# A change to a kernel

A Trainium2 kernel in raw Bass. Each change is traced through the code before it is run; then its result is given, and at the end why.

## The inputs

From the reference program:

~~~python
kernel_name = 'mk_xattn_ffn_d2_seqx_r2_418c9f'
~~~

The reference program's inputs, by name, type and shape:

~~~text
x: float32 [8, 100, 512]
ctx_1024: float32 [8, 722, 512]
L0_xattn_q_w: float32 [512, 512]
L0_xattn_q_b: float32 [512]
L0_xattn_k_w: float32 [512, 512]
L0_xattn_k_b: float32 [512]
L0_xattn_v_w: float32 [512, 512]
L0_xattn_v_b: float32 [512]
L0_xattn_o_w: float32 [512, 512]
L0_xattn_o_b: float32 [512]
L0_ffn_gamma: float32 [512]
L0_ffn_beta: float32 [512]
L0_ffn_Wg: float32 [8, 512]
L0_ffn_bg: float32 [8]
L0_ffn_W1: float32 [8, 2048, 512]
L0_ffn_b1: float32 [8, 2048]
L0_ffn_W2: float32 [8, 512, 2048]
L0_ffn_b2: float32 [8, 512]
L1_xattn_ln_g: float32 [512]
L1_xattn_ln_b: float32 [512]
L1_xattn_Wq: float32 [512, 1024]
L1_xattn_Wkv: float32 [512, 2048]
L1_xattn_Wm: float32 [512, 1024]
L1_xattn_Wo: float32 [1024, 512]
L1_xattn_bo: float32 [512]
L1_ffn_w_router: float32 [8, 512]
L1_ffn_w_gate: float32 [8, 1024, 512]
L1_ffn_w_up: float32 [8, 1024, 512]
L1_ffn_w_down: float32 [8, 512, 1024]
L1_ffn_ln_gamma: float32 [512]
L1_ffn_ln_beta: float32 [512]
~~~

## The kernel

This version passes the check below. Parts that the changes do not touch are left out, as marked.

~~~python
from contextlib import ExitStack
import numpy as np
import concourse.bass as bass
from concourse import mybir
F32 = mybir.dt.float32
F32R = mybir.dt.float32r
I32 = mybir.dt.int32
U32 = mybir.dt.uint32
ALU = mybir.AluOpType
ACT = mybir.ActivationFunctionType
AX = mybir.AxisListType.X
B, T, D, S = 8, 100, 512, 722
DC = D // 128
# ... lines 14 to 18 left out
H1, HD1 = 16, 64
INNER = H1 * HD1
IC = INNER // 128
KEYS = T + S
MB = [(T + 128 * i, min(128, KEYS - T - 128 * i)) for i in range(-(-S // 128))]
KB1 = [(0, T)] + MB
# ... lines 25 to 27 left out
    def __init__(self, eng, sem, first=0):
        self.eng, self.sem, self.first, self.n = eng, sem, first, 0
# ... lines 30 to 37 left out
class Core:
    def __init__(self, nc, ctx, a):
        self.nc, self.ctx, self.a, self.sems = nc, ctx, a, []
        self.ps = ctx.enter_context(nc.psum_tensor("banks", [128, 8, 512], F32))
        self.x = self.sb(ctx, "x_res", [T, B, D])
        self.ident = self.sb(ctx, "ident", [128, 128])
        self.nhalf = self.sb(ctx, "nhalf", [T, B])
        self.st = self.sb(ctx, "stats", [T, B, 6])
# ... lines 46 to 51 left out
    def sb(self, ctx, name, shape, dt=F32):
        return ctx.enter_context(self.nc.sbuf_tensor(name, shape, dt))
    def sem(self, name):
        self.sems.append(self.nc.alloc_semaphore(name=name))
        return self.sems[-1]
# ... lines 57 to 60 left out
def after(eng, sem, n):
    if type(n) is not int or n > 0:
        eng.wait_ge(sem, n)
def bc(ap, n):
    return ap.unsqueeze(len(ap.shape)).broadcast_to(list(ap.shape) + [n])
def aggregate(k, own, st, mv, rs, var_ready, some=range(B)):
# ... lines 67 to 77 left out
def at(tile, b):
    return tile[:, bass.ds(b, 1), :].rearrange("p b d -> p (b d)")
def attention_0(k):
    nc, a, ps = k.nc, k.a, k.ps
    with ExitStack() as c:
# ... lines 83 to 88 left out
        wv, wo = ([k.sb(c, f"a0_{n}_{part}", [128, DC, D], F32R) for part in ("hi", "lo")] for n in ("wv", "wo"))
        ctxT = [k.sb(c, f"a0_ctx{u}", [128, DC, T]) for u in range(2)]
# ... lines 91 to 97 left out
        PT = [k.sb(c, f"a0_PT{u}", [T, H0, T]) for u in range(2)]
        yT = [[k.sb(c, f"a0_y{part}{u}", [128, DC, T], F32R) for part in ("hi", "lo")] for u in range(2)]
        st = k.sb(c, "a0_st", [T, B, 6])
# ... lines 101 to 113 left out
        ctx_in = [k.sem(f"a0_ctx_in{u}") for u in range(2)]
# ... lines 115 to 119 left out
        pt, pts = k.sem("a0_pt_done"), k.sem("a0_pts_done")
        own_v = k.sem("a0_dve_own")
# ... lines 122 to 133 left out
        with nc.Block() as block:
# ... lines 135 to 189 left out
                def turn(b, u, first=False):
                    pe.wait_ge(m["xn"], done(b))
                    if not first:
                        pe.wait_ge(pts, 4 * b - 3)
                    for cc in range(DC):
                        mm = nc.tensor.transpose(ps[:, 6, T * cc:T * cc + T],
                                                 xn[u][:, 128 * cc:128 * cc + 128], k.ident[0:T, 0:T])
                    mm.then_inc(m["t"], 1)
# ... lines 198 to 224 left out
                def scores(b, u, part):
                    if part == 0:
                        pe.wait_ge(m["ks"], done(b))
                        pe.wait_ge(m["nm"], b + AHEAD)
                    for g in (2 * part, 2 * part + 1):
                        mm = nc.tensor.matmul(ps[0:T, g, 0:4 * T], qT[u][:, g, :],
                                              kD[u][:, g, :, :].rearrange("p h t -> p (h t)"),
                                              start=True, stop=True)
                    if part == 1:
                        mm.then_inc(m["s"], 1)
# ... lines 235 to 247 left out
                def attended(b, u, last):
                    pe.wait_ge(m["vs"], done(b))
                    if not last:
                        pe.wait_ge(m["ks"], done(b + 1))
                    for g in range(4):
                        pe.wait_ge(pts, 4 * b + g + 3)
                        for h in range(4 * g, 4 * g + 4):
                            mm = nc.tensor.matmul(ps[HD0 * (h % 4):HD0 * (h % 4) + HD0, 4, T * g:T * g + T],
                                                  v[u][:, HD0 * h:HD0 * h + HD0], PT[u][:, h, :],
                                                  start=True, stop=True)
                    mm.then_inc(m["y"], 1)
                def output(b, u, last):
                    pe.wait_ge(m["ys"], done(b))
                    if not last:
                        pe.wait_ge(m["vs"], done(b + 1))
                    pe.wait_ge(wl_done, 2)
                    split_product(yT[u], wo).then_inc(m["o"], 1)
# ... lines 265 to 270 left out
                def step(n, u, last):
                    projections(n, u)
                    turn_probabilities(n - 1, 1 - u, False)
                    scores(n, u, 0)
                    attended(n - 1, 1 - u, False)
                    scores(n, u, 1)
                    if not last:
                        turn(n + 1, 1 - u)
                    output(n - 1, 1 - u, False)
# ... lines 280 to 285 left out
            def _(dve):
# ... lines 287 to 308 left out
                def keys(b, u):
                    dve.wait_ge(m["kk"], done(b))
                    for r in range(4):
                        q = slice(32 * r, 32 * r + 32)
                        ins = nc.vector.tensor_tensor(kD[u][q, :, r, :],
                                                      ps[q, 4, 0:DC * T].rearrange("p (c t) -> p c t", c=DC),
                                                      bc(kb[q, :], T), ALU.add)
                    ins.then_inc(m["ks"], 1)
                def values(b, u):
                    dve.wait_ge(m["v"], done(b))
                    nc.vector.tensor_tensor(v[u][:], ps[0:T, 5, :], vb[:], ALU.add).then_inc(m["vs"], 1)
# ... lines 320 to 332 left out
                def highest(b, u, own, last=False):
                    dve.wait_ge(m["s"], done(b))
                    sc = ps[0:T, 0:4, 0:4 * T].rearrange("p g (h t) -> p g h t", h=4)
# ... lines 336 to 345 left out
                def normalise(b, u, own):
                    dve.wait_ge(m["e"], done(b))
                    own.link(nc.vector.reciprocal(rinv[:], sums[u][:]))
                    nc.vector.tensor_tensor(P[u][:], P[u][:], bc(rinv[:], T), ALU.mult).then_inc(m["p"], 1)
                def add_output(b, own):
                    dve.wait_ge(m["o"], done(b))
                    xb = at(k.x, b)
                    own.link(nc.vector.tensor_tensor(xb, xb, ps[0:T, 5, :], ALU.add))
                    nc.vector.tensor_tensor(xb, xb, ob[:], ALU.add).then_inc(m["os"], 1)
                    dve.wait_ge(m["os"], done(b))
                    nc.vector.bn_stats(at(k.st, b), xb)
# ... lines 357 to 375 left out
                def step(n, u, last):
                    own = Steps(dve, own_v, HEAD + STEP * (n - 1))
                    queries(n, u)
                    normalise(n - 1, 1 - u, own)
                    keys(n, u)
                    values(n, u)
                    if not last:
                        normalise_rows(n + 1, 1 - u)
                        context_low(n + 1, 1 - u)
                    attended_low(n - 1, 1 - u)
                    highest(n, u, own, last)
                    add_output(n - 1, own)
                    assert own.n == STEP
# ... lines 389 to 395 left out
            def _(act):
                act.sem_inc(m["e"], AHEAD)
                act.sem_inc(m["yh"], AHEAD)
                act.sem_inc(m["ch"], AHEAD)
# ... lines 400 to 427 left out
                def step(n, u, last):
                    if not last:
                        context_high(n + 1, 1 - u)
                    copy_turned(n - 1, 1 - u)
                    exponents(n, u)
                over_batches(act.Fori, head, step, copy_turned)
def route(k, layer, rows):
    nc, a, ps = k.nc, k.a, k.ps
    L = f"r{layer}_"
    with ExitStack() as c:
# ... lines 438 to 453 left out
        before = k.sb(c, L + "before", [T, B + 1, E])
# ... lines 455 to 466 left out
        both = k.sem(L + "both_norms")
        own_v, own_p, started = k.sem(L + "dve_own"), k.sem(L + "pool_own"), k.sem(L + "first_passes")
# ... lines 469 to 631 left out
def experts(k, layer, rows_in, s1=None):
    nc, a, ps = k.nc, k.a, k.ps
    L = f"e{layer}_"
    gated = layer == 1
    FG = 2 if gated else 4
    NB = 4 * FG
    ups = ["wgate", "wup"] if gated else ["w1"]
    CH = len(ups) + 1
    OUT = CH - 1
# ... lines 641 to 644 left out
    with ExitStack() as c:
# ... lines 646 to 662 left out
        c_in, x_in, ahead = k.sem(L + "c_in"), k.sem(L + "x_in"), k.sem(L + "ahead")
# ... lines 664 to 677 left out
        with nc.Block() as block:
            @block.sync
            def _(sp):
# ... lines 681 to 689 left out
                def load(j, e, chunks):
                    for g, i in chunks:
                        q = g * CH + i
                        src = a[ups[i] if i < OUT else f"wout{layer}"][bass.ds(e * FG + g, 1)]
# ... lines 694 to 697 left out
                first = expert(0)
# ... lines 699 to 730 left out
            def _(pe):
# ... lines 732 to 735 left out
                def turn(j):
                    pe.wait_ge(x_in, j * 16 + 16)
                    pe.wait_ge(xf_v, j + 1)
                    pe.wait_ge(xf_a, j + 1)
                    for s in range(2):
                        for cc in range(DC):
                            mm = nc.tensor.transpose(ps[:, 6 + s, 128 * cc:128 * cc + 128],
                                                     xs[:, s, 128 * cc:128 * cc + 128], k.ident[:])
                    mm.then_inc(t_done, 1)
                turn(0)
                with pe.Fori(0, n) as j:
                    for kb in range(NB + LAG):
                        if kb < NB:
# ... lines 749 to 752 left out
                            cut = slice(128 * (kb % 4), 128 * (kb % 4) + 128)
                            for i in range(len(ups)):
                                if kb % 4 == 0:
                                    pe.wait_ge(lo_done, Q * j + Q + g * CH + i + 1)
                                bank = 2 * i + kb % 2 if gated else kb % 4
                                wh, wl = hi[g % 2][i], lo[g % 2][i]
                                terms = [(w, x, cc) for cc in range(DC) for w, x in ((wh, xh), (wh, xl), (wl, xh))]
# ... lines 760 to 765 left out
                        if kb >= LAG:
# ... lines 767 to 774 left out
                            for s in range(2):
                                cut = slice(128 * s, 128 * s + 128)
# ... lines 777 to 895 left out
def combine(k, layer):
    nc, a, ps = k.nc, k.a, k.ps
    L = f"c{layer}_"
    EARLY = B - 2
    with ExitStack() as c:
# ... lines 901 to 911 left out
        wt, wc = k.sem(L + "turned"), k.sem(L + "dT_ready")
        dr, added = k.sem(L + "diagonals"), k.sem(L + "added")
        own_v = k.sem(L + "dve_own")
        fin, stored = k.sem(L + "out_ready"), k.sem(L + "stored")
        va, ri = k.sem(L + "variance"), k.sem(L + "rstd")
        with nc.Block() as block:
# ... lines 918 to 955 left out
            def _(dve):
# ... lines 957 to 978 left out
                else:
# ... lines 980 to 982 left out
                    for part in (slice(0, EARLY), slice(EARLY, B)):
# ... lines 984 to 991 left out
                        nc.vector.tensor_scalar(rs[:, part], mv[:, part, 1], EPS, None, ALU.add).then_inc(va, 1)
                    for b in range(B):
                        dve.wait_ge(ri, 1 if b < EARLY else 2)
                        nc.vector.scalar_tensor_tensor(out=k.x[:, b, :], in0=z[:, b, :], scalar=rs[:, b:b + 1],
                                                       in1=k.x[:, b, :], op0=ALU.mult, op1=ALU.add).then_inc(fin, 1)
class Attention1:
    AHEAD = 2
    def __init__(self, k, ctx):
        nc = k.nc
        self.q = nc.dram_tensor("own_q", (B, 128, IC, T), F32, kind="Internal").ap()
        self.kk = nc.dram_tensor("own_k", (B, 128, IC, T), F32, kind="Internal").ap()
        self.v = nc.dram_tensor("own_v", (B, T, INNER), F32, kind="Internal").ap()
        self.wo = k.sb(ctx, "a1_wo", [128, IC, D])
        self.gam = k.sb(ctx, "a1_gam", [128, DC])
# ... lines 1006 to 1012 stand in the diff
    def chunk(a, n):
        w, first = [(a["Wq"], 0), (a["Wkv"], 0), (a["Wkv"], INNER), (a["Wm"], 0)][n // 2]
        first += 512 * (n % 2)
        return w[:, first:first + 512].rearrange("(c p) n -> p c n", p=128)
def project(k, s1):
    nc, a, ps = k.nc, k.a, k.ps
    N = 4 * T
    with ExitStack() as c:
        CHUNKS = 8
        later = [k.sb(c, f"p_raw{n}", [128, DC, 512]) for n in range(4)]
        raw = [s1.ahead(n) if n < s1.AHEAD else later[n % 4][:] for n in range(CHUNKS)]
# ... lines 1024 to 1034 left out
        va, ri, own_v = k.sem("p_variance"), k.sem("p_rstd"), k.sem("p_dve_own")
        xn_r, t_done = k.sem("p_xn_ready"), k.sem("p_transposed")
        xf_v, ctx_in = k.sem("p_xf_dve"), k.sem("p_ctx_in")
# ... lines 1038 to 1040 left out
        pj, st_a, st_v = k.sem("p_projected"), k.sem("p_staged_act"), k.sem("p_staged_dve")
        st_out, st_free = k.sem("p_stored"), k.sem("p_stage_free")
        v_st, v_out = [k.sem(f"p_v_staged{u}") for u in range(2)], [k.sem(f"p_v_stored{u}") for u in range(2)]
        def row_bank(b, cc):
            return 4 + 2 * (b % 2) + cc // 2
        def out_of(t, i, half):
            return t[4 * half:4 * half + 4, :, 4 * i:4 * i + 4, :].rearrange("b p m t -> p b (m t)")
        with nc.Block() as block:
            @block.sync
            def _(sp):
                sp.sem_inc(st_free, 2)
                for n in range(s1.AHEAD, CHUNKS):
# ... lines 1053 to 1062 stand in the diff
                for t, n in ((s1.q, 0), (s1.kk, 1)):
                    for i in range(2):
                        for half in range(2):
                            g = 4 * n + 2 * i + half
                            pool.wait_ge(st_a, 2 * g + 2 + 2)
                            pool.wait_ge(st_v, 2 * g + 2 + 2)
                            pool.dma_start(out_of(t, i, half), stage[half][:].rearrange("p b m t -> p b (m t)"))\
                                .then_inc(st_out, 16)
                            pool.wait_ge(st_out, 16 * (g + 1))
                            pool.sem_inc(st_free, 1)
                for n in range(2):
                    for b in range(B):
                        u = b % 2
                        pool.wait_ge(v_st[u], 4 * n + b // 2 + 1)
                        pool.dma_start(s1.v[b][:, 512 * n:512 * n + 512], vst[u][:]).then_inc(v_out[u], 16)
# ... lines 1078 to 1080 left out
            def _(pe):
                pe.sem_inc(pj, 8)
                def turn(b):
                    pe.wait_ge(xn_r, b + 1)
                    if b >= 2:
                        pe.wait_ge(xf_r, b - 1)
                        pe.wait_ge(xf_v, b - 1)
                    for cc in range(DC):
                        mm = nc.tensor.transpose(ps[:, row_bank(b, cc), T * cc:T * cc + T],
                                                 xn[b % 2][:, 128 * cc:128 * cc + 128], k.ident[0:T, 0:T])
                    mm.then_inc(t_done, 1)
                for b in range(5):
                    turn(b)
                for t in range(2):
                    for i in range(2):
                        pe.wait_ge(lo_done, 2 * t + i + 1)
                        for half in range(2):
                            if t == 0 and i == 0:
                                pe.wait_ge(xl_r, 4 * half + 4)
                            for m in range(4):
                                job = 8 * i + 4 * half + m
                                pe.wait_ge(st_v if m % 2 else st_a, 8 * t + job // 2 + 1)
                                terms = [(w, x, cc) for cc in range(DC)
# ... lines 1104 to 1108 left out
                                mm.then_inc(pj, 1)
                                if t == 0 and job < 3:
                                    turn(5 + job)
                for n in range(2):
                    pe.wait_ge(lo_done, 4 + n + 1)
                    for b in range(B):
# ... lines 1115 to 1118 left out
                        terms = [(x, w, cc) for cc in range(DC)
# ... lines 1120 to 1123 left out
                        mm.then_inc(pj, 1)
            def staged_v(eng, copy, u):
                def run(n):
                    for b in range(u, B, 2):
                        eng.wait_ge(pj, 8 + 32 + 8 * n + b + 1)
                        if 4 * n + b // 2 >= 1:
                            eng.wait_ge(v_out[u], 16 * (4 * n + b // 2))
# ... lines 1131 to 1133 left out
            def _(dve):
# ... lines 1135 to 1157 left out
                for b in range(B):
                    if b >= 2:
                        dve.wait_ge(t_done, b - 1)
                    nc.vector.tensor_scalar(xn[b % 2][:], k.x[:, b, :], mv[:, b, 0:1], rs[:, b:b + 1],
                                            ALU.subtract, ALU.mult).then_inc(xn_r, 1)
# ... lines 1163 to 1169 left out
                for t in range(2):
                    for i in range(2):
                        for half in range(2):
                            dve.wait_ge(st_free, 4 * t + 2 * i + half + 1)
                            for m in (1, 3):
                                job = 8 * i + 4 * half + m
                                dve.wait_ge(pj, 16 * t + job + 8 + 1)
# ... lines 1177 to 1191 left out
            def _(act):
                act.sem_inc(st_a, 2)
                nc.scalar.copy(hi[0][:], raw[0]).then_inc(hi_done, 1)
                for b in range(B):
# ... lines 1196 to 1202 left out
                    nc.scalar.copy(xh[:, :, T * b:T * b + T], xf[:, :, T * b:T * b + T]).then_inc(xh_r, 1)
                def high(n, dst):
                    if n >= s1.AHEAD:
                        act.wait_ge(w_in[n], 16)
                    nc.scalar.copy(dst, raw[n]).then_inc(hi_done, 1)
                for t in range(2):
                    for i in range(2):
                        for half in range(2):
                            act.wait_ge(st_free, 4 * t + 2 * i + half + 1)
                            for m in (0, 2):
                                job = 8 * i + 4 * half + m
                                act.wait_ge(pj, 16 * t + job + 8 + 1)
                                nc.scalar.activation(stage[half][:, :, m, :], ps[:, m, 0:N].rearrange("p (b t) -> p b t", t=T),
                                                     ACT.Identity, scale=scale[t]).then_inc(st_a, 1)
                            if half == 0:
                                if i == 0:
                                    act.wait_ge(pj, 16 * t + 8)
                                    high(2 * t + 1, hi[1][:])
                                else:
                                    act.wait_ge(pj, 16 * t + 16)
                                    high(2 * t + 2, hi[0][:])
                run = staged_v(act, nc.scalar.copy, 0)
                act.wait_ge(pj, 8 + 32)
                high(5, hi[1][:])
                high(6, s1.wm[0][:, :, 0:512])
                run(0)
                high(7, s1.wm[0][:, :, 512:1024])
# ... lines 1230 to 1367 stand in the diff
                            r = slice(HD1 * two, HD1 * two + HD1)
                            mm = nc.tensor.matmul(ps[0:T, 2 * two + f, 0:wide], q[s][r, :],
# ... lines 1370 to 1479 stand in the diff
                    nc.vector.tensor_reduce(nmax[:, h:h + 1], two_banks(2 * two)[0:T, 0:KEYS], AX, ALU.max, negate=True)\
                        .then_inc(nm, 1)
                def normalise(p, m, two):
                    h = 2 * m + two
                    dve.wait_ge(ex, 2 * p + two + 1)
                    nc.vector.reciprocal(rinv[:, h:h + 1], sums[:, h:h + 1]).then_inc(ri, 1)
# ... lines 1486 to 1579 stand in the diff
        def routed(layer, s1=None):
            with ExitStack() as c:
                rows = k.sb(c, f"rows{layer}", [T, B, D])
                route(k, layer, rows)
                k.end_stage()
                experts(k, layer, rows, s1)
                k.end_stage()
        attention_0(k)
        k.end_stage()
        with ExitStack() as shared:
            s1 = Attention1(k, shared)
            routed(0, s1)
            combine(k, 0)
            k.end_stage()
            s1.context_weights(k, shared)
# ... lines 1595 to 1632 left out
~~~

## The check

Each version is built for the chip and then run in the instruction-level simulator with its race detector on. The run must end, and the outputs must be finite and agree with the reference within bounds. A version can fail by a data race, a semaphore race, a deadlock, NaN or inf, wrong values, a read of memory that it has not written, or a refusal by the build. The simulator fills memory that was never written with NaN and refuses most reads of bytes that still belong to an earlier tile.

## Change 1, to the kernel above

~~~diff
--- before.py
+++ after.py
@@ -1006,7 +1006,7 @@
         self.bet = k.sb(ctx, "a1_bet", [128, DC])
     def context_weights(self, k, ctx):
         self.wm = [k.sb(ctx, f"a1_wm{n}", [128, DC, INNER], F32R) for n in range(2)]
-        self.craw = [k.sb(ctx, f"a1_craw{u}", [128, DC, 128]) for u in range(3)]
+        self.craw = [k.sb(ctx, f"a1_craw{u}", [128, S]) for u in range(2)]
     def ahead(self, n):
         return self.wo[:, 4 * n:4 * n + 4, :]
     @staticmethod
@@ -1053,10 +1053,9 @@
                     if n >= s1.AHEAD + 4:
                         sp.wait_ge(lo_done, n - 3)
                     sp.dma_start(raw[n], s1.chunk(a, n)).then_inc(w_in[n], 16)
-                for nb in range(3):
-                    sp.dma_start(s1.craw[nb][:], a["ctxT"][0].rearrange("(c p) s -> p c s", p=128)
-                                 [:, :, 128 * nb:128 * nb + 128]).then_inc(ctx_in, 16)
-                sp.wait_ge(ctx_in, 48)
+                for cc in range(2):
+                    sp.dma_start(s1.craw[cc][:], a["ctxT"][0, 128 * cc:128 * cc + 128, :]).then_inc(ctx_in, 16)
+                sp.wait_ge(ctx_in, 32)
             @block.gpsimd
             def _(pool):
                 root(k, pool, rs[:], va, ri, 1)
@@ -1230,138 +1229,125 @@
                 run(1)
 def attend(k, s1):
     nc, a, ps = k.nc, k.a, k.ps
-    NB = len(MB)
-    NV = 2 * NB
-    ORDER = [(0, 0), (1, 0), (0, 1), (1, 1)] + [(nb, g) for nb in range(2, NB) for g in range(2)]
-    FINAL = [max(n for n in range(NV) if ORDER[n][0] == nb) for nb in range(NB)]
-    MIDDLE = {0: 0, 1: 2, 2: 3, 3: 5, 4: 7, 5: 9, 6: 10, 7: 11}
-    END = {0: 1, 2: 4, 3: 6, 4: 8}
-    def between(m, left):
-        return "output" if m == 1 else "values" if left >= 1 and m in END else "attended"
-    SPLIT = {0: (1, 2), 1: (1, 3), 2: (1, 4), 3: (1, 5), 6: (2, 0), 7: (2, 1)}
+    HALF = [(0, 362), (362, S - 362)]
     WIDE = [(0, 512), (512, KEYS - 512)]
     SLOTS = 4
-    assert KEYS - 512 >= 256 and len(MIDDLE) + len(END) == NV
+    PAIRS = B * IC
+    OUTPUT_AT = 1
+    SPLIT_AT = {1 + cc: cc for cc in range(DC)}
     with ExitStack() as c:
-        craw = s1.craw
-        ch = [k.sb(c, f"a1_ch{u}", [128, DC, 128], F32R) for u in range(3)]
-        cl = [k.sb(c, f"a1_cl{u}", [128, DC, 128], F32R) for u in range(3)]
+        craw = s1.craw + [k.sb(c, f"a1_craw{u}", [128, S]) for u in range(2, DC)]
+        ch = [k.sb(c, f"a1_ch{u}", [128, DC, S], F32R) for u in range(2)]
+        cl = [k.sb(c, f"a1_cl{u}", [128, DC, S], F32R) for u in range(2)]
         q = [k.sb(c, f"a1_q{u}", [128, T]) for u in range(SLOTS)]
         kT = [k.sb(c, f"a1_kT{u}", [128, KEYS]) for u in range(SLOTS)]
-        v = [k.sb(c, f"a1_v{u}", [128, len(KB1), INNER]) for u in range(2)]
+        v = [k.sb(c, f"a1_v{u}", [128, len(KB1), 128]) for u in range(SLOTS)]
         P = [k.sb(c, f"a1_P{u}", [T, KEYS]) for u in range(4)]
         PT = [k.sb(c, f"a1_PT{u}", [128, len(KB1), T]) for u in range(4)]
-        yT = k.sb(c, "a1_yT", [128, IC, T])
+        yT = [k.sb(c, f"a1_yT{u}", [128, IC, T]) for u in range(2)]
         bo = k.sb(c, "a1_bo", [T, D])
         nmax = k.sb(c, "a1_nmax", [T, H1])
         sums = k.sb(c, "a1_sums", [T, H1])
         rinv = k.sb(c, "a1_rinv", [T, H1])
-        craw_in = [k.sem(f"a1_craw_in{u}") for u in range(3)]
+        craw_in = [k.sem(f"a1_craw_in{cc}") for cc in range(DC)]
         ch_done, cl_done = k.sem("a1_ch_done"), k.sem("a1_cl_done")
-        qk_in = [k.sem(f"a1_qk_in{u}") for u in range(SLOTS)]
-        v_in = [k.sem(f"a1_v_in{u}") for u in range(2)]
-        val, val_v, val_a = k.sem("a1_values"), k.sem("a1_values_dve"), k.sem("a1_values_act")
-        tk, k_a, k_v = k.sem("a1_keys_turned"), k.sem("a1_keys_act"), k.sem("a1_keys_dve")
+        qk_in = [k.sem(f"a1_qk_in{s}") for s in range(SLOTS)]
+        v_in = [k.sem(f"a1_v_in{s}") for s in range(SLOTS)]
+        pj, k_a, k_v = k.sem("a1_projected"), k.sem("a1_keys_act"), k.sem("a1_keys_dve")
+        vt, v_done = k.sem("a1_values_turned"), k.sem("a1_values_copied")
         sc, nm, ex = k.sem("a1_scores"), k.sem("a1_max"), k.sem("a1_exp")
         ri, pn, pt = k.sem("a1_rinv"), k.sem("a1_prob"), k.sem("a1_prob_turned")
-        pt_v, pt_a = k.sem("a1_probT_dve"), k.sem("a1_probT_act")
+        pt_a, pt_v = k.sem("a1_probT0_act"), k.sem("a1_probT1_dve")
         yd, ys = k.sem("a1_y"), k.sem("a1_yT_ready")
         o_in = k.sem("a1_o_in")
         od, os_, own_v = k.sem("a1_o"), k.sem("a1_added"), k.sem("a1_dve_own")
         def two_banks(n):
             return ps[:, n:n + 2, :].rearrange("p a n -> p (a n)")
         def over_steps(eng, step):
-            def body(b, u, left):
-                for m in range(2, IC):
-                    step(b, u, m, left)
-                for m in range(2):
-                    step(b + 1, 1 - u, m, left - 1 if left < 2 else 2 if type(b) is not int else B - 2 - b)
-            for m in range(2):
-                step(0, 0, m, 2)
+            def batch(b, u):
+                for m in range(IC):
+                    step(b, u, m)
+            batch(0, 0)
             with eng.Fori(0, (B - 2) // 2) as i:
-                body(2 * i, 0, 2)
-                body(2 * i + 1, 1, 2)
-            body(B - 2, 0, 1)
-            body(B - 1, 1, 0)
+                batch(2 * i + 1, 1)
+                batch(2 * i + 2, 0)
+            batch(B - 1, 1)
         def exists(p):
-            return type(p) is not int or 0 <= p < B * IC
+            return type(p) is not int or 0 <= p < PAIRS
+        def later(b):
+            return type(b) is not int or b < B - 1
         with nc.Block() as block:
             @block.sync
             def _(sp):
-                def context(b, nb):
-                    b, nb = b + nb // NB, nb % NB
-                    if type(b) is int and b >= B:
-                        return
-                    first, size = MB[nb][0] - T, MB[nb][1]
-                    after(sp, cl_done, NB * b + nb - 2)
-                    src = a["ctxT"][bass.ds(b, 1)].rearrange("b (c p) s -> p (b c) s", p=128)
-                    sp.dma_start(craw[nb % 3][:, :, 0:size], src[:, :, first:first + size])\
-                        .then_inc(craw_in[nb % 3], 16)
+                def context(b, cc):
+                    after(sp, cl_done, DC * (b - 1) + cc + 1)
+                    sp.dma_start(craw[cc][:], a["ctxT"][bass.ds(b, 1), 128 * cc:128 * cc + 128, :]
+                                 .rearrange("b p s -> p (b s)")).then_inc(craw_in[cc], 16)
                 def own(b, m):
                     b, m = b + m // IC, m % IC
-                    if not exists(IC * b + m):
+                    p, s = IC * b + m, m % SLOTS
+                    if not exists(p):
                         return
-                    s = m % SLOTS
-                    after(sp, sc, IC * b + m - SLOTS + 1)
+                    after(sp, sc, p - SLOTS + 1)
                     sp.dma_start(q[s][:], s1.q[bass.ds(b, 1), :, m, :].rearrange("b p t -> p (b t)"))\
                         .then_inc(qk_in[s], 16)
                     sp.dma_start(kT[s][:, 0:T], s1.kk[bass.ds(b, 1), :, m, :].rearrange("b p t -> p (b t)"))\
                         .then_inc(qk_in[s], 16)
-                def own_values(b, u):
-                    after(sp, yd, IC * (b - 1))
-                    sp.dma_start(v[u][0:T, 0, :], s1.v[bass.ds(b, 1)].rearrange("b t n -> t (b n)"))\
-                        .then_inc(v_in[u], 16)
-                for u in range(3):
-                    sp.sem_inc(craw_in[u], 16)
+                    after(sp, yd, p - SLOTS + 1)
+                    sp.dma_start(v[s][0:T, 0, :], s1.v[bass.ds(b, 1), :, 128 * m:128 * m + 128]
+                                 .rearrange("b t n -> t (b n)")).then_inc(v_in[s], 16)
+                for cc in range(2):
+                    sp.sem_inc(craw_in[cc], 16)
+                for cc in range(2, DC):
+                    context(0, cc)
                 for m in range(SLOTS - 1):
                     own(0, m)
-                own_values(0, 0)
-                own_values(1, 1)
                 sp.dma_start(s1.wo[:], a["Wo"].rearrange("(c p) n -> p c n", p=128)).then_inc(o_in, 16)
                 sp.dma_start(bo[:], a["bo"].partition_broadcast(T)).then_inc(o_in, 16)
-                for nb in range(3, NB + 4):
-                    context(0, nb)
-                def step(b, u, m, left):
-                    if left >= 0:
-                        own(b, m + SLOTS - 1)
-                    if m in SPLIT and left >= SPLIT[m][0]:
-                        context(b + SPLIT[m][0], SPLIT[m][1] + 2)
-                    if m == 1 and left >= 1 and not (type(b) is int and b == 0):
-                        own_values(b + 1, 1 - u)
+                def step(b, u, m):
+                    own(b, m + SLOTS - 1)
+                    if m in SPLIT_AT and later(b):
+                        context(b + 1, SPLIT_AT[m])
                 over_steps(sp, step)
             @block.tensor
             def _(pe):
-                def values(b, n, bank):
-                    nb, g = ORDER[n]
-                    size = MB[nb][1]
-                    pe.wait_ge(cl_done, NB * b + nb + 1)
-                    terms = [(x, w, cc) for cc in range(DC) for x, w in
-                             ((ch[nb % 3], s1.wm[0]), (ch[nb % 3], s1.wm[1]), (cl[nb % 3], s1.wm[0]))]
-                    for t, (x, w, cc) in enumerate(terms):
-                        mm = nc.tensor.matmul(ps[0:size, bank, :], x[:, cc, 0:size],
-                                              w[:, cc, 512 * g:512 * g + 512],
-                                              start=t == 0, stop=t == len(terms) - 1)
-                    mm.then_inc(val, 1)
-                def values_copied(b, n):
-                    pe.wait_ge(val_v if n % 2 else val_a, NB * b + n // 2 + 1)
-                def values_ahead(b, n):
-                    if n == 0:
-                        values_copied(b, NV - 1)
+                def memory(p, b, u, m, half, first=False):
+                    if half == 0:
+                        after(pe, k_a, p)
+                        after(pe, ys, p - 3)
                     else:
-                        values_copied(b + 1, n - 1)
-                    if n == FINAL[0] + 1:
-                        pe.wait_ge(os_, b + 1)
-                    values(b + 1, n, 6)
-                def keys(p, m, u):
-                    after(pe, pt_v, 2 * p - 4)
-                    after(pe, pt_a, 2 * p - 4)
+                        after(pe, k_v, p)
+                    start, wide = HALF[half]
+                    for cc in range(DC):
+                        if m == 0 and half == 0:
+                            pe.wait_ge(cl_done, DC * b + cc + 1)
+                        cut = slice(128 * m, 128 * m + 128)
+                        for t, (w, x) in enumerate(((s1.wm[0], ch[u]), (s1.wm[0], cl[u]), (s1.wm[1], ch[u]))):
+                            mm = nc.tensor.matmul(ps[:, 6 + half, 0:wide], w[:, cc, cut], x[:, cc, start:start + wide],
+                                                  start=cc == 0 and t == 0, stop=cc == DC - 1 and t == 2)
+                    mm.then_inc(pj, 1)
+                def memory_ahead(b, u, m, half):
+                    if exists(IC * b + m + 2):
+                        if m + 2 < IC:
+                            memory(IC * b + m + 2, b, u, m + 2, half)
+                        else:
+                            memory(IC * b + m + 2, b + 1, 1 - u, m + 2 - IC, half)
+                def turn_values(p, m):
+                    pe.wait_ge(k_a, p + 1)
+                    pe.wait_ge(k_v, p + 1)
+                    if exists(p - 2):
+                        pe.wait_ge(pt_v, p - 1)
+                    else:
+                        after(pe, v_done, p)
                     for nb, (first, size) in enumerate(MB):
-                        o = 128 * nb
-                        mm = nc.tensor.transpose(ps[:, 4 + o // 512, o % 512:o % 512 + size],
-                                                 v[u][0:size, 1 + nb, 128 * m:128 * m + 128], k.ident[0:size, 0:size])
-                    mm.then_inc(tk, 1)
-                def scores(p, m):
+                        mm = nc.tensor.transpose(ps[0:size, 4 + nb // 4, 128 * (nb % 4):128 * (nb % 4) + 128],
+                                                 kT[m % SLOTS][:, first:first + size], k.ident[:])
+                    mm.then_inc(vt, 1)
+                def scores(p, b, m):
                     s = m % SLOTS
+                    pe.wait_ge(qk_in[s], 32 * (2 * b + m // SLOTS + 1))
+                    pe.wait_ge(k_a, p + 1)
+                    pe.wait_ge(k_v, p + 1)
                     after(pe, ex, 2 * p)
                     for f, (first, wide) in enumerate(WIDE):
                         for two in range(2):
@@ -1370,110 +1356,82 @@
                                                   kT[s][r, first:first + wide], start=True, stop=True)
                     mm.then_inc(sc, 1)
                 def turn(p, m, two):
-                    h = 2 * p + two
-                    pe.wait_ge(pn, h + 1)
-                    after(pe, pt_v, h)
-                    after(pe, pt_a, h)
+                    pe.wait_ge(pn, 2 * p + two + 1)
+                    if two == 0:
+                        after(pe, v_done, p + 2 if exists(p + 1) else p + 1)
+                    else:
+                        pe.wait_ge(pt_a, p + 1)
                     for n, (first, size) in enumerate(KB1):
                         mm = nc.tensor.transpose(ps[0:size, 4 + n // 5, T * (n % 5):T * (n % 5) + T],
                                                  P[(2 * m + two) % 4][:, first:first + size], k.ident[0:T, 0:T])
                     mm.then_inc(pt, 1)
-                def attended(p, m, u):
-                    pe.wait_ge(pt_v, 2 * p + 2)
-                    pe.wait_ge(pt_a, 2 * p + 2)
-                    pe.wait_ge(ys, p - 1 + 2)
+                def attended(p, b, m):
+                    s = m % SLOTS
+                    pe.wait_ge(pt_a, p + 1)
+                    pe.wait_ge(pt_v, p + 1)
+                    pe.wait_ge(v_done, p + 1)
+                    pe.wait_ge(v_in[s], 16 * (2 * b + m // SLOTS + 1))
+                    if exists(p + 3):
+                        pe.wait_ge(k_a, p + 4)
+                    else:
+                        pe.wait_ge(ys, p)
                     for n, (first, size) in enumerate(KB1):
                         for two in range(2):
-                            h = 2 * m + two
-                            mm = nc.tensor.matmul(ps[64 * two:64 * two + 64, 7, 128 * (m % 2):128 * (m % 2) + T],
-                                                  v[u][0:size, n, HD1 * h:HD1 * h + HD1], PT[h % 4][0:size, n, :],
+                            mm = nc.tensor.matmul(ps[HD1 * two:HD1 * two + HD1, 6, 384:384 + T],
+                                                  v[s][0:size, n, HD1 * two:HD1 * two + HD1],
+                                                  PT[(2 * m + two) % 4][0:size, n, :],
                                                   start=n == 0, stop=n == len(KB1) - 1)
                     mm.then_inc(yd, 1)
-                def step(b, u, m, left):
-                    p = IC * b + m
-                    if left >= 0:
-                        pe.wait_ge(qk_in[m % SLOTS], 32 * (2 * b + m // SLOTS + 1))
-                        pe.wait_ge(k_a, p + 1)
-                        pe.wait_ge(k_v, p + 1)
-                        scores(p, m)
-                    ahead = left >= (1 if m == IC - 1 else 0)
-                    if ahead:
-                        if m == IC - 1:
-                            values_copied(b + 1, NV - 2)
-                            keys(p + 1, 0, 1 - u)
-                        else:
-                            if m + 1 == IC // 2:
-                                values_copied(b, NV - 1)
-                            keys(p + 1, m + 1, u)
-                    what = between(m, left)
-                    def heads():
-                        if exists(p - 2):
-                            if m == 2:
-                                pe.wait_ge(v_in[u], 8 * (b - u) + 16)
-                            attended(p - 2, (m - 2) % IC, u if m >= 2 else 1 - u)
-                    if what != "attended":
-                        heads()
-                    if left >= 1 and m in MIDDLE:
-                        values_ahead(b, MIDDLE[m])
-                    if exists(p - 1):
-                        if ahead:
-                            pe.wait_ge(k_a, p + 2)
-                            pe.wait_ge(k_v, p + 2)
-                        turn(p - 1, (m - 1) % IC, 0)
-                    if what == "attended":
-                        heads()
-                    elif what == "values":
-                        values_ahead(b, END[m])
-                    elif exists(p - 2):
-                        output(b, left)
-                    if exists(p - 1):
-                        turn(p - 1, (m - 1) % IC, 1)
-                def output(b, left):
-                    pe.wait_ge(ys, IC * b + 2)
-                    if left >= 1:
-                        values_copied(b + 1, MIDDLE[1])
-                    elif type(b) is int:
-                        pe.wait_ge(os_, b)
+                def output(b, u):
+                    pe.wait_ge(ys, IC * (b + 1))
+                    if later(b):
+                        pe.wait_ge(k_v, IC * (b + 1) + OUTPUT_AT + 3)
                     for j in range(IC):
-                        mm = nc.tensor.matmul(ps[0:T, 6, :], yT[:, j, :], s1.wo[:, j, :],
+                        mm = nc.tensor.matmul(ps[0:T, 7, :], yT[u][:, j, :], s1.wo[:, j, :],
                                               start=j == 0, stop=j == IC - 1)
                     mm.then_inc(od, 1)
-                for n in range(NV):
-                    if n >= 4:
-                        values_copied(0, n - 4)
-                    values(0, n, n % 4)
-                values_copied(0, NV - 2)
-                values_copied(0, NV - 1)
-                keys(0, 0, 0)
+                def back(b, m):
+                    return (b, m - 1) if m >= 1 else (b - 1, IC - 1)
+                def step(b, u, m):
+                    p = IC * b + m
+                    scores(p, b, m)
+                    prev = exists(p - 1)
+                    if prev:
+                        turn(p - 1, back(b, m)[1], 0)
+                    memory_ahead(b, u, m, 0)
+                    if prev:
+                        turn(p - 1, back(b, m)[1], 1)
+                    if m == OUTPUT_AT + 1:
+                        after(pe, os_, b)
+                    memory_ahead(b, u, m, 1)
+                    if exists(p + 1):
+                        turn_values(p + 1, (m + 1) % IC)
+                    if prev:
+                        attended(p - 1, *back(b, m))
+                    if m == OUTPUT_AT and exists(p - IC):
+                        output(b - 1, 1 - u)
+                for half in range(2):
+                    memory(0, 0, 0, 0, half)
+                for half in range(2):
+                    memory(1, 0, 0, 1, half)
+                turn_values(0, 0)
                 pe.wait_ge(o_in, 32)
                 over_steps(pe, step)
-            def copy_values(eng, copy, done, b, u, n, bank):
-                nb, g = ORDER[n]
-                size = MB[nb][1]
-                eng.wait_ge(val, NV * b + n + 1)
-                copy(v[u][0:size, 1 + nb, 512 * g:512 * g + 512], ps[0:size, bank, :]).then_inc(done, 1)
-            def begin(split, evacuate):
-                for nb in range(3):
-                    split(0, nb)
-                for n in range(NV):
-                    evacuate(0, 0, n, n % 4)
-                    if n in FINAL and FINAL.index(n) + 3 < NB + 2:
-                        split(0, FINAL.index(n) + 3)
+                for two in range(2):
+                    turn(PAIRS - 1, IC - 1, two)
+                attended(PAIRS - 1, B - 1, IC - 1)
+                output(B - 1, 1)
             @block.vector
             def _(dve):
-                dve.sem_inc(os_, 1)
-                def split(b, nb):
-                    b, nb = b + nb // NB, nb % NB
-                    size = MB[nb][1]
-                    dve.wait_ge(ch_done, NB * b + nb + 1)
-                    nc.vector.tensor_tensor(cl[nb % 3][:, :, 0:size], craw[nb % 3][:, :, 0:size],
-                                            ch[nb % 3][:, :, 0:size].bitcast(F32), ALU.subtract).then_inc(cl_done, 1)
-                def evacuate(b, u, n, bank):
-                    if n % 2 == 1:
-                        copy_values(dve, nc.vector.tensor_copy, val_v, b, u, n, bank)
+                def split(b, u, cc):
+                    dve.wait_ge(ch_done, DC * b + cc + 1)
+                    nc.vector.tensor_tensor(cl[u][:, cc, :], craw[cc][:], ch[u][:, cc, :].bitcast(F32), ALU.subtract)\
+                        .then_inc(cl_done, 1)
                 def keys(p, m):
-                    dve.wait_ge(tk, p + 1)
-                    nc.vector.tensor_copy(kT[m % SLOTS][:, T + 512:KEYS], ps[:, 5, 0:S - 512]).then_inc(k_v, 1)
+                    dve.wait_ge(pj, 2 * p + 2)
+                    start, wide = HALF[1]
+                    nc.vector.tensor_copy(kT[m % SLOTS][:, T + start:T + start + wide], ps[:, 7, 0:wide])\
+                        .then_inc(k_v, 1)
                 def highest(p, m, two):
                     h = 2 * m + two
                     dve.wait_ge(sc, p + 1)
@@ -1486,94 +1444,90 @@
                     dve.wait_ge(ri, 2 * p + two + 1)
                     nc.vector.tensor_scalar(P[h % 4][:], P[h % 4][:], rinv[:, h:h + 1], None, ALU.mult)\
                         .then_inc(pn, 1)
-                def turned(p, m, two):
-                    dve.wait_ge(pt, 2 * p + two + 1)
-                    nc.vector.tensor_copy(PT[(2 * m + two) % 4][:, 5:7, :].rearrange("p n t -> p (n t)"),
-                                          ps[:, 5, 0:2 * T]).then_inc(pt_v, 1)
-                def step(b, u, m, left):
+                def turned(p, m):
+                    dve.wait_ge(pt, 2 * p + 2)
+                    to = PT[(2 * m + 1) % 4]
+                    nc.vector.tensor_copy(to[:, 0:5, :].rearrange("p n t -> p (n t)"), ps[:, 4, 0:5 * T])
+                    nc.vector.tensor_copy(to[:, 5:7, :].rearrange("p n t -> p (n t)"), ps[:, 5, 0:2 * T])\
+                        .then_inc(pt_v, 1)
+                def add_output(b):
+                    xb = at(k.x, b)
+                    dve.wait_ge(od, b + 1)
+                    nc.vector.tensor_tensor(xb, xb, ps[0:T, 7, :], ALU.add).then_inc(os_, 1)
+                    dve.wait_ge(os_, b + 1)
+                    nc.vector.tensor_tensor(xb, xb, bo[:], ALU.add).then_inc(own_v, 1)
+                    dve.wait_ge(own_v, b + 1)
+                    nc.vector.bn_stats(at(k.st, b), xb)
+                def step(b, u, m):
                     p = IC * b + m
-                    if left >= 0:
-                        highest(p, m, 0)
-                        highest(p, m, 1)
-                    if left >= (1 if m == IC - 1 else 0):
-                        keys(p + 1, (m + 1) % IC)
-                    if left >= 0:
-                        normalise(p, m, 0)
-                        normalise(p, m, 1)
-                    if left >= 1 and m in MIDDLE:
-                        evacuate(b + 1, 1 - u, MIDDLE[m], 6)
+                    highest(p, m, 0)
+                    highest(p, m, 1)
+                    normalise(p, m, 0)
                     if exists(p - 1):
-                        turned(p - 1, (m - 1) % IC, 0)
-                    if left >= 1 and m in END:
-                        evacuate(b + 1, 1 - u, END[m], 6)
-                    if exists(p - 1):
-                        turned(p - 1, (m - 1) % IC, 1)
-                    if m in SPLIT and left >= SPLIT[m][0]:
-                        split(b + SPLIT[m][0], SPLIT[m][1])
-                    if m == 1 and exists(p - 2):
-                        xb = at(k.x, b - 1)
-                        dve.wait_ge(od, b)
-                        nc.vector.tensor_tensor(xb, xb, ps[0:T, 6, :], ALU.add).then_inc(own_v, 1)
-                        dve.wait_ge(own_v, b)
-                        nc.vector.tensor_tensor(xb, xb, bo[:], ALU.add).then_inc(os_, 1)
-                        dve.wait_ge(os_, b + 1)
-                        nc.vector.bn_stats(at(k.st, b - 1), xb)
-                begin(split, evacuate)
-                keys(0, 0)
+                        turned(p - 1, (m - 1) % IC)
+                    normalise(p, m, 1)
+                    if exists(p + 2):
+                        keys(p + 2, (m + 2) % IC)
+                    if m in SPLIT_AT and later(b):
+                        split(b + 1, 1 - u, SPLIT_AT[m])
+                    if m == OUTPUT_AT and exists(p - IC):
+                        add_output(b - 1)
+                for cc in range(DC):
+                    split(0, 0, cc)
+                for m in range(2):
+                    keys(m, m)
                 over_steps(dve, step)
+                turned(PAIRS - 1, IC - 1)
+                add_output(B - 1)
             @block.scalar
             def _(act):
-                act.sem_inc(ys, 2)
-                def split(b, nb):
-                    b, nb = b + nb // NB, nb % NB
-                    size = MB[nb][1]
-                    act.wait_ge(craw_in[nb % 3], 32 * b + 16 * (nb // 3) + 16)
-                    pb, pn_ = (b, nb - 3) if nb >= 3 else (b - 1, nb + 3)
-                    after(act, val, NV * pb + FINAL[pn_] + 1)
-                    nc.scalar.copy(ch[nb % 3][:, :, 0:size], craw[nb % 3][:, :, 0:size]).then_inc(ch_done, 1)
-                def evacuate(b, u, n, bank):
-                    if n % 2 == 0:
-                        copy_values(act, nc.scalar.copy, val_a, b, u, n, bank)
+                def split(b, u, cc):
+                    act.wait_ge(craw_in[cc], 16 * b + 16)
+                    nc.scalar.copy(ch[u][:, cc, :], craw[cc][:]).then_inc(ch_done, 1)
                 def keys(p, m):
-                    act.wait_ge(tk, p + 1)
-                    nc.scalar.copy(kT[m % SLOTS][:, T:T + 512], ps[:, 4, :]).then_inc(k_a, 1)
+                    act.wait_ge(pj, 2 * p + 1)
+                    start, wide = HALF[0]
+                    nc.scalar.copy(kT[m % SLOTS][:, T + start:T + start + wide], ps[:, 6, 0:wide]).then_inc(k_a, 1)
                 def exponent(p, m, two):
                     h = 2 * m + two
                     act.wait_ge(nm, 2 * p + two + 1)
                     nc.scalar.activation(P[h % 4][:], two_banks(2 * two)[0:T, 0:KEYS], ACT.Exp, bias=nmax[:, h:h + 1],
                                          accum_out=sums[:, h:h + 1]).then_inc(ex, 1)
-                def turned(p, m, two):
-                    act.wait_ge(pt, 2 * p + two + 1)
-                    nc.scalar.copy(PT[(2 * m + two) % 4][:, 0:5, :].rearrange("p n t -> p (n t)"), ps[:, 4, 0:5 * T])\
-                        .then_inc(pt_a, 1)
-                def attended(p, m):
+                def turned(p, m):
+                    act.wait_ge(pt, 2 * p + 1)
+                    to = PT[2 * m % 4]
+                    nc.scalar.copy(to[:, 0:5, :].rearrange("p n t -> p (n t)"), ps[:, 4, 0:5 * T])
+                    nc.scalar.copy(to[:, 5:7, :].rearrange("p n t -> p (n t)"), ps[:, 5, 0:2 * T]).then_inc(pt_a, 1)
+                def values(p, m):
+                    act.wait_ge(vt, p + 1)
+                    to = v[m % SLOTS]
+                    nc.scalar.copy(to[:, 1:5, :].rearrange("p n d -> p (n d)"), ps[:, 4, :])
+                    nc.scalar.copy(to[:, 5:7, :].rearrange("p n d -> p (n d)"), ps[:, 5, 0:256]).then_inc(v_done, 1)
+                def attended(p, u, m):
                     act.wait_ge(yd, p + 1)
-                    nc.scalar.copy(yT[:, m, :], ps[:, 7, 128 * (m % 2):128 * (m % 2) + T]).then_inc(ys, 1)
-                def step(b, u, m, left):
+                    nc.scalar.copy(yT[u][:, m, :], ps[:, 6, 384:384 + T]).then_inc(ys, 1)
+                def step(b, u, m):
                     p = IC * b + m
-                    if left >= (1 if m == IC - 1 else 0):
-                        keys(p + 1, (m + 1) % IC)
-                    if left >= 0:
-                        exponent(p, m, 0)
-                        exponent(p, m, 1)
-                    what = between(m, left)
-                    if exists(p - 2) and what != "attended":
-                        attended(p - 2, (m - 2) % IC)
-                    if left >= 1 and m in MIDDLE:
-                        evacuate(b + 1, 1 - u, MIDDLE[m], 6)
                     if exists(p - 1):
-                        turned(p - 1, (m - 1) % IC, 0)
-                    if exists(p - 2) and what == "attended":
-                        attended(p - 2, (m - 2) % IC)
-                    if what == "values":
-                        evacuate(b + 1, 1 - u, END[m], 6)
+                        turned(p - 1, (m - 1) % IC)
+                    exponent(p, m, 0)
+                    exponent(p, m, 1)
+                    if exists(p + 2):
+                        keys(p + 2, (m + 2) % IC)
+                    if exists(p + 1):
+                        values(p + 1, (m + 1) % IC)
                     if exists(p - 1):
-                        turned(p - 1, (m - 1) % IC, 1)
-                    if m in SPLIT and left >= SPLIT[m][0]:
-                        split(b + SPLIT[m][0], SPLIT[m][1])
-                begin(split, evacuate)
-                keys(0, 0)
+                        attended(p - 1, u if m >= 1 else 1 - u, (m - 1) % IC)
+                    if m in SPLIT_AT and later(b):
+                        split(b + 1, 1 - u, SPLIT_AT[m])
+                for cc in range(DC):
+                    split(0, 0, cc)
+                for m in range(2):
+                    keys(m, m)
+                values(0, 0)
                 over_steps(act, step)
+                turned(PAIRS - 1, IC - 1)
+                attended(PAIRS - 1, 1, IC - 1)
 def build(nc, a):
     with ExitStack() as ctx:
         k = Core(nc, ctx, a)
~~~

### Trace

1. Hunks in order.
- `context_weights`: `craw` becomes two `[128, S]` tiles.
- `project` sync: two context loads, `ctx_in` waited to 32.
- `attend` set-up: `ch`/`cl` become two batch buffers, `v` four pair slots, `yT` two buffers. `pj`, `vt` and `v_done` replace `val`, `val_v`, `val_a` and `tk`.
- Sync: `context` per 128-row chunk, `own` also loads `v`.
- PE: `memory` into banks 6/7, `turn_values` into 4/5, `attended` into bank 6 columns 384:484, `output` into bank 7.
- DVE: `split`, `keys` (bank 7), `turned` (odd heads), `add_output`.
- ACT: `split`, `keys` (bank 6), `turned` (even heads), `values`, `attended`.

2. Constants and space. KEYS = 822; MB has five blocks of 128 and one of 82; KB1 has 7; PAIRS = 64. Bytes per partition in `attend`: craw 5776, ch 23104, cl 23104, q 1600, kT 13152, v 14336, P 13152, PT 11200, yT 6400, bo 2048, small 192: 114064. Shared wo, wm, gam/bet and craw: 16384 + 32768 + 32 + 5776 = 54960. Core's printed tiles take 17120. The total is near 186 KB, well below 208 KiB. In `project`, craw shrinks from 6144 to 5776.

3. Is the arithmetic the same? The terms are hi·hi, hi·lo and lo·hi over four chunks, with `start=cc == 0 and t == 0`. The result is channels by memory keys, which is directly kT; widths 362 and 360 fit a bank. `turn_values` transposes `[128, size]` into `[size, 128]` at 128·(nb%4) of bank 4 + nb//4. `values` copies bank 4 0:512 to blocks 1..4 and bank 5 0:256 to blocks 5, 6, as KB1 orders them.

4. Bank 6, PE step p. `memory(p+2)` half 0 waits `k_a` ≥ p+2 (ACT has read pair p+1) and `ys` ≥ p-1 (ACT has copied attended p-2, issued in step p-1). `attended(p-1)` waits `k_a` ≥ p+3, so ACT has read pair p+2. At p = 62 and 63 it waits `ys` ≥ 61 and 62, and the final call waits 63; each covers the previous copy, while keys(63) was already waited at p = 61. Could `start=True` at columns 384 spoil a sum? The Trainium skill's PSUM page says `first_mm` clears the whole bank's bits in written quadrants, not data. The memory group is finished by then, and the two interleaved head groups occupy partitions 0-63 and 64-127, separate quadrants. Closed.

5. Bank 7. `memory(p+2)` half 1 waits `k_v` ≥ p+2. `output(b-1)` at m = 1 waits `k_v` ≥ 8b+4, which is keys(8b+3), the last half-1 group issued. The next half-1 group, at m = 2, first waits `os_` ≥ b, and the add that reads bank 7 makes that increment. The last output is safe because `scores(63)` waited `k_v` ≥ 64, and m = 2 of batch 7 waited `os_` ≥ 7.

6. Banks 4/5 in step p:
- `turn(p-1,0)` waits `v_done` ≥ p+1, so ACT has copied values(p).
- `turn(p-1,1)` waits `pt_a` ≥ p.
- `turn_values(p+1)` waits `pt_v` ≥ p.
At p = 0, `turn_values(1)` waits `v_done` ≥ 1. Is `turn(63,0)` exposed to DVE still reading turn(62,1), since no `turn_values(64)` exists? `attended(62)` precedes it on PE and waits `pt_v` ≥ 63. Both copies of a pair run on one engine; the skill calls ACT and DVE strict FIFO, so the increment on the second stands behind the first.

7. Partial rows: block 5 has 82 rows, yet `ps[:, 5, 0:256]` is read over 128 partitions. Does that hit never-written PSUM? `project` writes columns 200:400 of bank 5 on all partitions through `row_bank`. Rows 82-127 of columns 128:200 depend on earlier stages. `experts` puts its up products in banks 0-3 and its turns in 6/7; the output bank lines are left out. The copied rows are not consumed: `attended` takes `v[s][0:size, n, ...]` and `PT[...][0:size, n, :]`. This remains a small unknown.

8. SBUF slots.
- kT slot of p+2 was used by pair p-2. The copies wait `pj` ≥ 2p+5 or 2p+6, groups issued after `scores(p)`. DMA into columns 0:T for p+3 waits `sc` ≥ p, hence scores(p-1); `turn_values` does not read those columns.
- v slot of p+1 was read by attended(p-3) in step p-2; `vt` comes later. DMA for p+3 waits `yd` ≥ p.
- PT for p-1 was last read by attended(p-3), before turn(p-1) on PE.
- P for p is rewritten after `sc`, which follows turn(p-2).
- ch/cl for b+1 are written at m = 1..4, after ACT and DVE `keys(p+2)`, whose `pj` lies beyond the last memory group of batch b-1.
- craw reload waits `cl_done` ≥ 4b+cc+1; that subtract itself followed `ch_done`, so both readers are finished.
- yT of batch b+2 is written after a `yd` that PE issues well after output(b).

9. Counts. `craw_in` gets 16 by `sem_inc` for chunks 0, 1 and by DMA for chunks 2, 3; batch b waits 16b+16. `qk_in` gets 32 per use and use 2b+m//4 waits the full count; `v_in` likewise with 16. Reuse of a slot is issued only after its consumer, so no later DMA can fill an earlier wait. The removed initial increments on `os_` and `ys` match the new thresholds. bo is ordered by PE's `o_in` wait, then `od`.

10. Progress. Start: ACT and DVE split four chunks; PE runs memory(0); ACT and DVE keys(0) release memory(1). ACT values(0) needs `turn_values(0)`, which needs only `k_a` and `k_v` ≥ 1.
In step p, ACT's turned(p-1) needs turn 0; DVE's turned needs turn 1, which needs `pn` ≥ 2p from step p-1. ACT's keys(p+2) and values(p+1) precede attended(p-1), matching PE.
SP's own(p+3) waits `yd` ≥ p before context(b+1,cc). ACT's split sits after attended(p-1), so nothing PE needs there lies behind the DMA. At m = 1 DVE runs keys(p+2) before add_output, so output's `k_v` ≥ 8b+4 is met; its `ys` ≥ 8b came in ACT step 8b. No cycle appears.

11. Ends. The Fori covers batches 1..6 with matching parity. Batch 7 has integer indices, so `later` and `exists` suppress excess loads, splits and memory groups. The tail drains pair 63 on PE, DVE and ACT.

12. Forecast: a pass. The riskiest new access is sharing bank 6 between projection and attended output, closed by `pe.wait_ge(k_a, p + 4)` and `after(pe, ys, p - 3)`. The residual doubt is the unused PSUM rows of step 7.

Verdict before the run: it passes the check (chance of passing: 83 in 100).

### Result

The version passed the check. It also gave the right result on a Trainium2 chip.

## Why change 1 passed

A near version failed with a data race:

~~~text
PsumBankConflict: PSUM bank conflict (core 0): PE WRITE(banks) and the earlier Activation READ(banks) both use PSUM bank 4, partitions 0-31, and nothing orders them: the earlier instruction is Activation instruction #506 and engine PE is only synchronized with Activation instructions through #505.
Prior Instruction I-8115 : ACT TensorCopy wait:S[a1_values_turned]>=1 out=[dt.float32@a1_v0_set+128:[[896, 128], [1, 512]]] in=[dt.float32@banks_set+2048:[[4096, 128], [1, 512]]] 
[cut]
~~~

From that version to this one (the hunks that bear on the fault; 6 others are left out):

~~~diff
--- before.py
+++ after.py
@@ -1335,5 +1336,8 @@
                     pe.wait_ge(k_a, p + 1)
                     pe.wait_ge(k_v, p + 1)
-                    after(pe, pt_v, p - 1)
+                    if exists(p - 2):
+                        pe.wait_ge(pt_v, p - 1)
+                    else:
+                        after(pe, v_done, p)
                     for nb, (first, size) in enumerate(MB):
                         mm = nc.tensor.transpose(ps[0:size, 4 + nb // 4, 128 * (nb % 4):128 * (nb % 4) + 128],
~~~

Banks 4 and 5 serve three producers in turn: the values transposes and the two probability transposes. The weak point is the first trip. ACT's prologue runs `keys(0)`, `keys(1)`, `values(0)`, while PE in step 0 issues `scores(0)`, half 0 and half 1 of `memory(2)`, then `turn_values(1)`.

In the near version `after(pe, pt_v, p - 1)` with p = 1 is a wait for 0, so nothing is emitted. Of ACT's increments in this stage PE had then waited for none later than `k_a` ≥ 2, which is `keys(1)`, likely the message's #505. The next ACT instruction, #506, reads bank 4 into `a1_v0` behind `a1_values_turned` ≥ 1: the first copy of `values(0)`. The message does not print the PE write, but `turn_values(1)` is the likely one.

Here the branch `after(pe, v_done, p)` gives `v_done` ≥ 1, and that increment sits on the second copy. From p = 2, `pt_v` ≥ p-1 covers DVE, and PE already waited `v_done` ≥ p in `turn(p-2, 0)`.

The PSUM page of the Trainium skill requires engines to be kept apart by bank and quadrant; the message applies it to partitions 0-31. Six other hunks of the same diff are not printed, and no run shown tests the printed hunk alone.

The trace in hindsight. The forecast was right. Step 6 decided it: "At p = 0, `turn_values(1)` waits `v_done` ≥ 1" is the wait the near version lacked. Step 12 named bank 6 as the riskiest place, whereas the fault shown was in bank 4; its closing lines for bank 6 hold on recount. The 114064 and 54960 byte sums, the `pj`, `k_a`, `k_v` and `ys` thresholds and the batch ranges come out the same. Step 7 left open rows 82-127 of columns 128:200 in bank 5, which rested on left-out lines; the simulator's pass settles that no refused read or harmful NaN arose there. The correct chip result is reported separately.

To carry over. When PSUM banks are shared in turn by a software pipeline, evaluate each wait threshold on the first trips: one that falls to 0 orders nothing, so check that something else covers the prologue's reader of that bank.
